# Clearing of the block-diagonal key buffer at attention start-up, and the placement of the LayerNorm step in the attention walk

A Trainium2 kernel in raw Bass, reviewed for correctness before it was run.

## The reference

~~~python
import numpy as np
import jax
import jax.numpy as jnp
def _softmax(x, axis=-1):
    return jax.nn.softmax(x, axis=axis)
def _gelu(x):
    return jax.nn.gelu(x, approximate=True)
def _silu(x):
    return jax.nn.silu(x)
def _sigmoid(x):
    return jax.nn.sigmoid(x)
def _layernorm(x, axis=-1, eps=1e-05):
    m = jnp.mean(x, axis=axis, keepdims=True)
    v = jnp.var(x, axis=axis, keepdims=True)
    return (x - m) / jnp.sqrt(v + eps)
def _scatter_add(tgt, idx, src, axis=0):
    return tgt.at[idx].add(src)
def _segment_sum(src, seg, n):
    return jax.ops.segment_sum(src, seg, n)
kernel_name = 'mk_xattn_ffn_d2_seqx_r8_aa60d1'
def setup_inputs(seed: int=0):
    np.random.seed(seed)
    _w = jnp.asarray
    def _rec_inputs():
        import jax
        import jax.numpy as jnp
        _rk = jax.random.key(seed)
        x = -0.0002928 + 1 * jax.random.normal(jax.random.fold_in(_rk, 1), (64, 128, 128), jnp.float32)
        _lenS = 128 - jax.random.randint(jax.random.fold_in(_rk, 7), (64,), 0, max(1, 128 // 4) + 1, jnp.int32)
        _lenS2 = 77 - jax.random.randint(jax.random.fold_in(_rk, 8), (64,), 0, max(1, 77 // 4) + 1, jnp.int32)
        _ctx_1024P = jax.random.normal(jax.random.fold_in(_rk, 11), (64, 16, 128), jnp.float32)
        _ctx_1024c = jax.random.dirichlet(jax.random.fold_in(_rk, 511), 0.3 * jnp.ones((16,), jnp.float32), (64, 77))
        _ctx_1024t = jnp.einsum('bsk,bkd->bsd', _ctx_1024c, _ctx_1024P)
        _ctx_1024t = _ctx_1024t * jax.lax.rsqrt(jnp.mean(jnp.square(_ctx_1024t)) + 1e-12) * 0.953939
        ctx_1024 = -1.39393e-06 + 0.999914 * (_ctx_1024t + 0.3 * jax.random.normal(jax.random.fold_in(_rk, 611), (64, 77, 128), jnp.float32))
        _validS = jnp.arange(128)[None, :] < _lenS[:, None]
        _validS2 = jnp.arange(77)[None, :] < _lenS2[:, None]
        _causal = jnp.tril(jnp.ones((128, 128), dtype=bool))
        mask_BxSxS2_bk1 = jnp.broadcast_to(_validS2[:, None, :], (64, 128, 77))
        return (x, ctx_1024, mask_BxSxS2_bk1)
    x, ctx_1024, mask_BxSxS2_bk1 = _rec_inputs()
    def _L0_xattn_setup():
        import jax, jax.numpy as jnp
        import numpy as np
        DIM = 128
        NUM_HEADS = 16
        HEAD_DIM = DIM // NUM_HEADS
        SCALE = HEAD_DIM ** (-0.5)
        key = jax.random.key(seed)
        ks = jax.random.split(key, 8)
        B, QL, KL = (2, 256, 256)
        s = DIM ** (-0.5)
        return {'q': jax.random.normal(ks[0], (B, QL, DIM), jnp.float32), 'k': jax.random.normal(ks[1], (B, KL, DIM), jnp.float32), 'v': jax.random.normal(ks[2], (B, KL, DIM), jnp.float32), 'Wq': jax.random.normal(ks[3], (DIM, DIM), jnp.float32) * s, 'Wk': jax.random.normal(ks[4], (DIM, DIM), jnp.float32) * s, 'Wv': jax.random.normal(ks[5], (DIM, DIM), jnp.float32) * s, 'Wo': jax.random.normal(ks[6], (DIM, DIM), jnp.float32) * s, 'bo': jax.random.normal(ks[7], (DIM,), jnp.float32) * 0.02}
    _L0_xattn_all = _L0_xattn_setup()
    _L0_xattn_in = {k: v for k, v in _L0_xattn_all.items() if k in ('Wq', 'Wk', 'Wv', 'Wo', 'bo')}
    del _L0_xattn_all
    def _L0_ffn_setup():
        import jax, jax.numpy as jnp
        import numpy as np
        TEMPERATURE = 0.5
        CAPACITY_FACTOR = 1.25
        TOP_K = 1
        key = jax.random.key(seed)
        ks = jax.random.split(key, 5)
        B, S, D, H, E = (4, 256, 128, 256, 8)
        s = 0.02
        return {'x': jax.random.normal(ks[0], (B, S, D), jnp.float32), 'gate_w': jax.random.normal(ks[1], (E, D), jnp.float32) * s, 'gate_b': jnp.zeros((E,), jnp.float32), 'rms_w': jnp.ones((E,), jnp.float32), 'w1': jax.random.normal(ks[2], (E, D, H), jnp.float32) * s, 'b1': jnp.zeros((E, H), jnp.float32), 'w2': jax.random.normal(ks[3], (E, H, D), jnp.float32) * s, 'b2': jnp.zeros((E, D), jnp.float32)}
    _L0_ffn_all = _L0_ffn_setup()
    _L0_ffn_in = {k: v for k, v in _L0_ffn_all.items() if k in ('gate_w', 'gate_b', 'rms_w', 'w1', 'b1', 'w2', 'b2')}
    del _L0_ffn_all
    def _L1_xattn_setup():
        import jax, jax.numpy as jnp
        import numpy as np
        DIM = 128
        HEADS = 16
        DIM_HEAD = 64
        INNER = HEADS * DIM_HEAD
        B, N = (2, 256)
        key = jax.random.key(seed)
        ks = jax.random.split(key, 8)
        q = jax.random.normal(ks[0], (B, N, DIM), dtype=jnp.float32)
        k = jax.random.normal(ks[1], (B, N, DIM), dtype=jnp.float32)
        v = jax.random.normal(ks[2], (B, N, DIM), dtype=jnp.float32)
        causal = jnp.triu(jnp.ones((N, N), dtype=jnp.bool_), k=1)
        mask = jnp.broadcast_to(causal, (B, N, N))
        s = 0.02
        Wq = jax.random.normal(ks[3], (DIM, INNER), dtype=jnp.float32) * s
        Wk = jax.random.normal(ks[4], (DIM, INNER), dtype=jnp.float32) * s
        Wv = jax.random.normal(ks[5], (DIM, INNER), dtype=jnp.float32) * s
        Wo = jax.random.normal(ks[6], (INNER, DIM), dtype=jnp.float32) * s
        bo = jnp.zeros((DIM,), dtype=jnp.float32)
        return {'q': q, 'k': k, 'v': v, 'mask': mask, 'Wq': Wq, 'Wk': Wk, 'Wv': Wv, 'Wo': Wo, 'bo': bo}
    _L1_xattn_all = _L1_xattn_setup()
    _L1_xattn_in = {k: v for k, v in _L1_xattn_all.items() if k in ('Wq', 'Wk', 'Wv', 'Wo', 'bo')}
    del _L1_xattn_all
    def _L1_ffn_setup():
        import jax, jax.numpy as jnp
        import numpy as np
        DIM = 128
        HIDDEN = 512
        N_EXPERTS = 8
        K = 2
        TEMP = 1.0
        def _expert_ffn(xf, wa, ba, wb, bb):
            h = xf @ wa.T + ba
            h1, h2 = jnp.split(h, 2, axis=-1)
            h = jax.nn.silu(h1) * h2
            return h @ wb.T + bb
        key = jax.random.key(seed)
        ks = jax.random.split(key, 7)
        s = 0.02
        x = jax.random.normal(ks[0], (4, 256, DIM), dtype=jnp.float32)
        router_w = jax.random.normal(ks[1], (N_EXPERTS, DIM), dtype=jnp.float32) * s
        router_b = jnp.zeros((N_EXPERTS,), dtype=jnp.float32)
        w1 = jax.random.normal(ks[2], (N_EXPERTS, 2 * HIDDEN, DIM), dtype=jnp.float32) * s
        b1 = jnp.zeros((N_EXPERTS, 2 * HIDDEN), dtype=jnp.float32)
        w2 = jax.random.normal(ks[3], (N_EXPERTS, DIM, HIDDEN), dtype=jnp.float32) * s
        b2 = jnp.zeros((N_EXPERTS, DIM), dtype=jnp.float32)
        return {'x': x, 'router_w': router_w, 'router_b': router_b, 'w1': w1, 'b1': b1, 'w2': w2, 'b2': b2}
    _L1_ffn_all = _L1_ffn_setup()
    _L1_ffn_in = {k: v for k, v in _L1_ffn_all.items() if k in ('router_w', 'router_b', 'w1', 'b1', 'w2', 'b2')}
    del _L1_ffn_all
    return {'x': x, 'ctx_1024': ctx_1024, 'mask_BxSxS2_bk1': mask_BxSxS2_bk1, 'L0_xattn_Wq': _L0_xattn_in['Wq'], 'L0_xattn_Wk': _L0_xattn_in['Wk'], 'L0_xattn_Wv': _L0_xattn_in['Wv'], 'L0_xattn_Wo': _L0_xattn_in['Wo'], 'L0_xattn_bo': _L0_xattn_in['bo'], 'L0_ffn_gate_w': _L0_ffn_in['gate_w'], 'L0_ffn_gate_b': _L0_ffn_in['gate_b'], 'L0_ffn_rms_w': _L0_ffn_in['rms_w'], 'L0_ffn_w1': _L0_ffn_in['w1'], 'L0_ffn_b1': _L0_ffn_in['b1'], 'L0_ffn_w2': _L0_ffn_in['w2'], 'L0_ffn_b2': _L0_ffn_in['b2'], 'L1_xattn_Wq': _L1_xattn_in['Wq'], 'L1_xattn_Wk': _L1_xattn_in['Wk'], 'L1_xattn_Wv': _L1_xattn_in['Wv'], 'L1_xattn_Wo': _L1_xattn_in['Wo'], 'L1_xattn_bo': _L1_xattn_in['bo'], 'L1_ffn_router_w': _L1_ffn_in['router_w'], 'L1_ffn_router_b': _L1_ffn_in['router_b'], 'L1_ffn_w1': _L1_ffn_in['w1'], 'L1_ffn_b1': _L1_ffn_in['b1'], 'L1_ffn_w2': _L1_ffn_in['w2'], 'L1_ffn_b2': _L1_ffn_in['b2']}
def reference(x, ctx_1024, mask_BxSxS2_bk1, L0_xattn_Wq, L0_xattn_Wk, L0_xattn_Wv, L0_xattn_Wo, L0_xattn_bo, L0_ffn_gate_w, L0_ffn_gate_b, L0_ffn_rms_w, L0_ffn_w1, L0_ffn_b1, L0_ffn_w2, L0_ffn_b2, L1_xattn_Wq, L1_xattn_Wk, L1_xattn_Wv, L1_xattn_Wo, L1_xattn_bo, L1_ffn_router_w, L1_ffn_router_b, L1_ffn_w1, L1_ffn_b1, L1_ffn_w2, L1_ffn_b2):
    import jax
    import jax.numpy as jnp
    def _L0_xattn_ref(q, k, v, Wq, Wk, Wv, Wo, bo):
        import jax, jax.numpy as jnp
        import numpy as np
        DIM = 128
        NUM_HEADS = 16
        HEAD_DIM = DIM // NUM_HEADS
        SCALE = HEAD_DIM ** (-0.5)
        B, QL, _ = q.shape
        KL = k.shape[1]
        qh = (q @ Wq.T).reshape(B, QL, NUM_HEADS, HEAD_DIM)
        kh = (k @ Wk.T).reshape(B, KL, NUM_HEADS, HEAD_DIM)
        vh = (v @ Wv.T).reshape(B, KL, NUM_HEADS, HEAD_DIM)
        attn = jnp.einsum('bnhc,bmhc->bhnm', qh, kh) * SCALE
        attn = jax.nn.softmax(attn, axis=-1)
        out = jnp.einsum('bhnm,bmhc->bnhc', attn, vh).reshape(B, QL, DIM)
        return out @ Wo.T + bo
    def _L0_ffn_ref(x, gate_w, gate_b, rms_w, w1, b1, w2, b2):
        import jax, jax.numpy as jnp
        import numpy as np
        TEMPERATURE = 0.5
        CAPACITY_FACTOR = 1.25
        TOP_K = 1
        B, S, D = x.shape
        E = gate_w.shape[0]
        xf = x.reshape(-1, D)
        N = xf.shape[0]
        logits = xf @ gate_w.T + gate_b
        eps = jnp.finfo(logits.dtype).eps
        ms = jnp.mean(logits * logits, axis=-1, keepdims=True)
        logits = logits * jax.lax.rsqrt(ms + eps) * rms_w
        gates = jax.nn.softmax(logits / TEMPERATURE, axis=-1)
        g, idx = jax.lax.top_k(gates, TOP_K)
        g, idx = (g[:, 0], idx[:, 0])
        capacity = min(int(np.ceil(N * TOP_K / E * CAPACITY_FACTOR)), N)
        counts = jnp.zeros((E,), jnp.int32).at[idx].add(1)
        active = (counts > 0) & (capacity >= 1)
        mask = active[idx].astype(gates.dtype)
        masked = g * mask
        norm_g = masked / (masked + 1e-06)
        h = jax.nn.gelu(jnp.einsum('nd,edh->neh', xf, w1) + b1, approximate=False)
        y = jnp.einsum('neh,ehd->ned', h, w2) + b2
        out = (y * norm_g[:, None, None]).sum(axis=1)
        return out.reshape(B, S, D)
    def _L1_xattn_ref(q, k, v, mask, Wq, Wk, Wv, Wo, bo):
        import jax, jax.numpy as jnp
        import numpy as np
        DIM = 128
        HEADS = 16
        DIM_HEAD = 64
        INNER = HEADS * DIM_HEAD
        B, N = (2, 256)
        h, d = (HEADS, DIM_HEAD)
        scale = d ** (-0.5)
        b, n, _ = q.shape
        def heads_split(x):
            return x.reshape(b, -1, h, d).transpose(0, 2, 1, 3)
        qh = heads_split(q @ Wq)
        kh = heads_split(k @ Wk)
        vh = heads_split(v @ Wv)
        dots = jnp.einsum('bhid,bhjd->bhij', qh, kh) * scale
        mask_value = -jnp.finfo(dots.dtype).max
        dots = jnp.where(mask[:, None, :, :], mask_value, dots)
        attn = jax.nn.softmax(dots, axis=-1)
        out = jnp.einsum('bhij,bhjd->bhid', attn, vh)
        out = out.transpose(0, 2, 1, 3).reshape(b, n, h * d)
        out = out @ Wo + bo
        return out
    def _L1_ffn_ref(x, router_w, router_b, w1, b1, w2, b2):
        import jax, jax.numpy as jnp
        import numpy as np
        DIM = 128
        HIDDEN = 512
        N_EXPERTS = 8
        K = 2
        TEMP = 1.0
        def _expert_ffn(xf, wa, ba, wb, bb):
            h = xf @ wa.T + ba
            h1, h2 = jnp.split(h, 2, axis=-1)
            h = jax.nn.silu(h1) * h2
            return h @ wb.T + bb
        b, t, d = x.shape
        logits = (x @ router_w.T + router_b) / TEMP
        topk_val, topk_idx = jax.lax.top_k(logits, K)
        weights = jax.nn.softmax(topk_val, axis=-1)
        xf = x.reshape(-1, d)
        outs = jax.vmap(_expert_ffn, in_axes=(None, 0, 0, 0, 0))(xf, w1, b1, w2, b2)
        outs = jnp.transpose(outs, (1, 0, 2))
        idx = topk_idx.reshape(-1, K)
        gathered = jnp.take_along_axis(outs, idx[:, :, None], axis=1)
        combined = (gathered * weights.reshape(-1, K, 1)).sum(axis=1)
        return combined.reshape(b, t, d)
    x = x + _L0_xattn_ref(_layernorm(x, axis=-1), ctx_1024, ctx_1024, L0_xattn_Wq, L0_xattn_Wk, L0_xattn_Wv, L0_xattn_Wo, L0_xattn_bo)
    x = x + _L0_ffn_ref(_layernorm(x, axis=-1), L0_ffn_gate_w, L0_ffn_gate_b, L0_ffn_rms_w, L0_ffn_w1, L0_ffn_b1, L0_ffn_w2, L0_ffn_b2)
    x = x + _L1_xattn_ref(_layernorm(x, axis=-1), ctx_1024, ctx_1024, mask_BxSxS2_bk1, L1_xattn_Wq, L1_xattn_Wk, L1_xattn_Wv, L1_xattn_Wo, L1_xattn_bo)
    x = x + _L1_ffn_ref(_layernorm(x, axis=-1), L1_ffn_router_w, L1_ffn_router_b, L1_ffn_w1, L1_ffn_b1, L1_ffn_w2, L1_ffn_b2)
    return x
_drawn_inputs = setup_inputs
def setup_inputs(seed=0):
    import zlib
    import numpy as np
    out = dict(_drawn_inputs(seed))
    spreads = {'L0_ffn_gate_b': (0.0, 2.0),
     'L0_ffn_rms_w': (1.0, 0.6),
     'L0_ffn_b1': (0.0, 0.1),
     'L0_ffn_b2': (0.0, 0.1),
     'L1_xattn_bo': (0.0, 0.1),
     'L1_ffn_router_b': (0.0, 0.1),
     'L1_ffn_b1': (0.0, 0.8),
     'L1_ffn_b2': (0.0, 0.484)}
    factors = {'L0_xattn_bo': 2.952,
     'L0_ffn_gate_w': 64.0,
     'L1_xattn_Wq': 8.0,
     'L1_xattn_Wk': 8.0,
     'L1_ffn_w1': 6.839,
     'L1_ffn_w2': 6.717}
    for name, (base, spread) in spreads.items():
        noise = np.random.default_rng([zlib.crc32(name.encode()), seed]).standard_normal(out[name].shape)
        drawn = base * np.exp(spread * noise) if base else spread * noise
        out[name] = jnp.asarray(drawn.astype(out[name].dtype))
    for name, factor in factors.items():
        out[name] = (out[name] * factor).astype(out[name].dtype)
    return out
~~~

## The kernel before

This version passed the check below.

Parts that the change does not touch are left out, as marked.

~~~python
from contextlib import ExitStack
import concourse.bass as bass
from concourse import mybir
F32 = mybir.dt.float32
F32R = mybir.dt.float32r
BF16 = mybir.dt.bfloat16
U8 = mybir.dt.uint8
ALU = mybir.AluOpType
ACT = mybir.ActivationFunctionType
AX = mybir.AxisListType
P = 128
NB = 64
KL = 77
NH = 16
GB = 4
NG = NB // GB
UH = 8
UPG = 2 * GB
EPS = 1e-5
NE = 8
RB = 4
MASKED = -3.3895313892515355e38
def need(eng, sem, value):
    if not (isinstance(value, int) and value <= 0):
        eng.wait_ge(sem, value)
def split(nc, hi, lo, full, sem, at):
# ... lines 27 to 34 left out
class Constants:
    def __init__(self, nc, ctx, ident_in):
        def sb(name, shape, dt):
            return ctx.enter_context(nc.sbuf_tensor(name, shape, dt))
# ... lines 39 to 41 left out
        ident_loaded = ctx.enter_context(nc.semaphore("ident_loaded"))
        const_made = ctx.enter_context(nc.semaphore("const_made"))
        self.passed = ctx.enter_context(nc.semaphore("passed"))
# ... lines 45 to 55 left out
def wait_apart(eng, const, sem, value):
    need(eng, sem, value)
    if not isinstance(value, int):
        eng.sem_inc(const.passed, 1)
class Norm:
# ... lines 61 to 79 left out
    def scaling(self, dve, g):
        dve.wait_ge(self.rstd_done, g + 1)
        for j in range(GB):
            self.nc.vector.tensor_scalar(self.xn[:, j, :], self.X[:, g * GB + j, :], self.mv[:, j, 0:1],
                                    self.rstd[:, j:j + 1], ALU.subtract, ALU.mult).then_inc(self.xn_done, 1)
    def on_pool(self, pool, g):
        pool.wait_ge(self.step, (g + 1) * (2 * GB + 1))
        self.nc.gpsimd.tensor_tensor(self.rstd[:], self.ve[:], self.const.minus_half[:, 0:GB],
                                     ALU.pow).then_inc(self.rstd_done, 1)
def attention(nc, const, X, MV, layer, x_in, ctx_in, mask_in, wq, wk, wv, wo, bo, signs):
    small = layer == 0
    DH = 8 if small else 64
    INNER = NH * DH
    SCALE = float(DH) ** -0.5
    VW = DH + 1
    QC = 4 if small else 8
    KW = GB * KL
    KBW = 4 * KL if small else 2 * KL
    CPB = 1 if small else 2
    NV = 1 if small else 2 * GB
    OC = INNER // P
    OH = 8 if small else 4
    SQ = 4 if small else 2
    tag = f"L{layer}_"
    FRONT = [("xt", 0), ("ct", 0)] + [("k", c) for c in range(QC)] + [("q", c) for c in range(QC)] \
# ... lines 105 to 118 left out
    TAIL = sum(len(tail_of(t)) for t in range(2 * UPG))
    BODY = 2 * (len(FRONT) + UPG * (UH // OH) + TAIL)
    assert BODY % RB == 0
    with ExitStack() as ctx:
        def sb(name, shape, dt):
            return ctx.enter_context(nc.sbuf_tensor(tag + name, shape, dt))
        def sem(name):
            return ctx.enter_context(nc.semaphore(tag + name))
        S = ctx.enter_context(nc.psum_tensor(tag + "S", [P, 2, 512], F32))
        PT = ctx.enter_context(nc.psum_tensor(tag + "PT", [P, 2, 512], F32))
        R = ctx.enter_context(nc.psum_tensor(tag + "R", [P, RB, 512], F32))
        WQ = [sb(f"WQ{i}", [P, QC * P], F32R) for i in range(2)]
        WK = [sb(f"WK{i}", [P, QC * P], F32R) for i in range(2)]
        WV = [sb(f"WV{i}", [P, INNER], F32R) for i in range(2)]
        WO = [sb(f"WO{i}", [P, OC * P], F32R) for i in range(2)]
# ... lines 134 to 138 left out
        QD = F32R if small else F32
        qT = sb("qT", [P, 2, QC, GB * P], QD)
        kbd = sb("kbd", [P, 2, QC, GB, KBW], QD)
        Sm = sb("Sm", [P, 2, UH, KL], F32)
        if small:
# ... lines 144 to 147 left out
        else:
            mk = sb("mk", [P, 2, GB, KL], U8)
            mb = sb("mb", [P, 2, GB, KL], BF16)
            raw = kbd[:].rearrange("p a c b k -> p (a c b k)")
        V = sb("V", [KL, 2, GB, NH, VW], F32)
        nmax = sb("nmax", [P, 2, UH], F32)
        PTs = sb("PTs", [KL, 2, 2, 512], F32)
        rden = sb("rden", [P, 2, OH], F32)
        O = sb("O", [P, 2, GB, NH, DH] if small else [P, 2, UH, DH], F32)
        OT = [sb(f"OT{i}", [P, max(1, OC // 2), SQ * P], F32R) for i in range(2)]
# ... lines 158 to 161 left out
        prepared = sem("prepared")
        ready = sem("ready")
        x_loaded = [sem(f"x_loaded{i}") for i in range(2)]
        ctx_loaded = sem("ctx_loaded")
# ... lines 166 to 182 left out
        new_stats = sem("new_stats")
        mv_done = sem("mv_done")
        Vrows = V[:].rearrange("p a b h w -> p a (b h) w")
        ring_base = [0]
        def walk(eng, do, exp_after_transposes=False):
            job = [0]
            ring_base[0] = 0
            def take():
                job[0] += 1
                return (job[0] - 1) % RB, ring_base[0] + (job[0] - 1) // RB, job[0] - 1
            def tail(t, g, par):
                for kind, c in tail_of(t):
                    do.tail(kind, c, g, par, take())
            def pair(h, first, last):
                for par in range(2):
                    for st in range(UPG):
                        g, u = 2 * h + par, (2 * h + par) * UPG + st
                        final = last and par == 1
                        nst, npar = (st + 1) % UPG, (par + (st + 1) // UPG) % 2
                        more = not (final and st == UPG - 1)
                        if more and not exp_after_transposes:
                            do.scores(u + 1, nst, npar, g + 1 if nst == 0 else g)
                        do.transposes(u, st)
                        if more and exp_after_transposes:
                            do.scores(u + 1, nst, npar, g + 1 if nst == 0 else g)
                        if st < UPG - 1 and not final:
                            for kind, c in front_of(st):
                                do.front(kind, c, g + 1, 1 - par, h + par, take())
                        if st == UPG - 1 and not last:
                            for kind, c in front_of(st):
                                do.front(kind, c, g + 2, par, h + 1, take())
                        if not (first and par == 0):
                            tail(st + UPG, g - 1, 1 - par)
                        tail(st, g, par)
                        if not small:
                            for cc in range(UH // OH):
                                do.values(u, st, par, cc, take())
                        elif not (first and par == 0 and st == 0):
                            for cc in range(UH // OH):
                                do.values(u - 1, (st - 1) % UPG, par if st else 1 - par, cc, take())
                        if st == 4 and not last:
                            do.norm(g + 2, par, h + 1)
                        if st == UPG - 2 and not last:
                            do.scaling(g + 2)
            do.norm(0, 0, 0)
            do.scaling(0)
            for kind, c in FRONT:
                do.front(kind, c, 0, 0, 0, take())
            do.scores(0, 0, 0, 0)
            do.norm(1, 1, 0)
            do.scaling(1)
            for kind, c in FRONT[:2]:
                do.front(kind, c, 1, 1, 0, take())
            pair(0, True, False)
            with eng.Fori(1, NG // 2 - 1) as h:
                ring_base[0] = (h - 1) * (BODY // RB)
                pair(h, False, False)
            ring_base[0] = (NG // 2 - 3) * (BODY // RB)
            pair(NG // 2 - 1, False, True)
            for t in range(UPG, 2 * UPG):
                tail(t, NG - 1, 1)
                if t == UPG and small:
                    for cc in range(UH // OH):
                        do.values(NG * UPG - 1, UPG - 1, 1, cc, take())
        YT = sum(kind == "yt" for t in range(2 * UPG) for kind, _ in tail_of(t))
        OTJ = sum(kind == "ot" for t in range(2 * UPG) for kind, _ in tail_of(t))
        def ot_job(bank):
            return R[:, bank, :].rearrange("p (c t) -> p c t", t=P)
        def ot_slot(part, c):
            if small:
                return part[:, 0, :].rearrange("p (c t) -> p c t", t=P)
            return part[:, :, (c % 2) * P:(c % 2 + 1) * P]
        with nc.Block() as block:
            @block.sync
            def _(sp):
                for t, w in enumerate((wq, wk, wv, wo)):
                    dst = raw[:, t * INNER:(t + 1) * INNER]
                    if t == 3 and not small:
                        dst = dst.rearrange("p (c d) -> p c d", c=OC)
                        w = w.rearrange("(c p) d -> p c d", p=P)
                    sp.dma_start(dst, w).then_inc(w_loaded, 16)
                sp.dma_start(bo_col[:], bo.unsqueeze(1)).then_inc(w_loaded, 16)
                if small:
                    sp.dma_start(sgn[:], signs).then_inc(w_loaded, 16)
                def load(g, par):
                    if x_in is not None:
                        sp.dma_start(X[:, bass.ds(g * GB, GB), :],
                                     x_in[bass.ds(g * GB, GB)].rearrange("b s d -> s b d")
                                     ).then_inc(x_loaded[par], 16)
                    if not small:
                        wait_apart(sp, const, mask_done, g - 1)
                        sp.dma_start(mk[:, par], mask_in[bass.ds(g * GB, GB)].rearrange("b s k -> s b k")
                                     ).then_inc(mask_loaded[par], 16)
                    wait_apart(sp, const, ct_hi, g)
                    sp.dma_start(cx[:], ctx_in[bass.ds(g * GB, GB)].rearrange("b k d -> k b d")
                                 ).then_inc(ctx_loaded, 16)
                load(0, 0)
                load(1, 1)
                with sp.Fori(1, NG // 2) as h:
                    for par in range(2):
                        load(2 * h + par, par)
            @block.gpsimd
            def _(pool):
                class do:
                    @staticmethod
                    def front(kind, c, g, par, h, job):
                        bank, n, _ = job
                        if kind == "ct" and not small:
                            pool.wait_ge(mask_loaded[par], 16 * h + 16)
                            wait_apart(pool, const, s_full, UPG * (g - 1))
                            nc.gpsimd.tensor_scalar(mb[:, par], mk[:, par], MASKED, None,
                                                    ALU.mult).then_inc(mask_done, 1)
                        if kind == "k" and small:
                            wait_apart(pool, const, ring_done[bank], n + 1)
                            for r in range(4):
                                rows = slice(32 * r, 32 * r + 32)
                                nc.gpsimd.tensor_copy(
                                    kbd[rows, par, c, :, r * KL:(r + 1) * KL],
                                    kst[rows, c, :].rearrange("p (b k) -> p b k", b=GB)).then_inc(kbd_done, 1)
                    @staticmethod
                    def norm(g, par, h):
                        if small:
                            need(pool, kbd_done, 4 * QC * g)
                        norm.on_pool(pool, g)
                    scaling = scores = transposes = values = tail = staticmethod(lambda *a: None)
                pool.wait_ge(ready, 2)
                walk(pool, do)
            @block.scalar
            def _(act):
                class do:
                    @staticmethod
                    def front(kind, c, g, par, h, job):
                        bank, n, _ = job
                        if kind == "q" and not small:
                            return
                        act.wait_ge(ring_full[bank], n + 1)
                        if kind == "xt":
                            nc.scalar.copy(xT[0][:], R[:, bank, :]).then_inc(xt_hi, 1)
                        elif kind == "ct":
                            nc.scalar.copy(cT[0][:], R[:, bank, 0:KW]).then_inc(ct_hi, 1)
                        elif kind == "q":
                            nc.scalar.copy(rounded[:, bank, :], R[:, bank, :]).then_inc(qk_hi, 1)
                        elif kind == "k" and small:
                            nc.scalar.copy(rounded[:, bank, 0:KW], R[:, bank, 0:KW]).then_inc(qk_hi, 1)
                        elif kind == "k":
                            for r in range(2):
                                rows = slice(64 * r, 64 * r + 64)
                                last = nc.scalar.copy(kbd[rows, par, c, :, r * KL:(r + 1) * KL],
                                                      R[rows, bank, 0:KW].rearrange("p (b k) -> p b k", b=GB))
                            last.then_inc(ring_done[bank], 1)
                        elif small:
                            nc.scalar.copy(Vrows[:, par, :, 0:DH],
                                           R[0:KL, bank, :].rearrange("p (h w) -> p h w", w=DH)
                                           ).then_inc(ring_done[bank], 1)
                        else:
                            nc.scalar.copy(Vrows[:, par, UH * c:UH * (c + 1), 0:DH],
                                           R[0:KL, bank, :].rearrange("p (h w) -> p h w", w=DH)
                                           ).then_inc(ring_done[bank], 1)
                    @staticmethod
                    def scores(u, st, par, g):
                        act.wait_ge(sub_done, u + 1)
                        s = Sm[:, st % 2].rearrange("p h k -> p (h k)")
                        nc.scalar.activation(s, s, ACT.Exp, scale=SCALE).then_inc(exp_done, 1)
                    @staticmethod
                    def transposes(u, st):
                        for cc in range(2):
                            act.wait_ge(pt_full, 2 * u + cc + 1)
                            nc.scalar.copy(PTs[:, st % 2, cc, :], PT[0:KL, cc, :]).then_inc(pt_done, 1)
                    @staticmethod
                    def tail(kind, c, g, par, job):
                        bank, n, _ = job
                        if kind == "yt" or (kind == "y" and c % 2):
                            return
                        act.wait_ge(ring_full[bank], n + 1)
                        if kind == "ot":
                            nc.scalar.copy(ot_slot(OT[0], c), ot_job(bank)).then_inc(ot_hi, 1)
                        else:
                            nc.scalar.activation(yT[:], R[:, bank, 0:SQ * P], ACT.Identity, bias=bo_col[:]
                                                 ).then_inc(ring_done[bank], 1)
                    values = norm = scaling = staticmethod(lambda *a: None)
                act.wait_ge(ready, 2)
                walk(act, do, exp_after_transposes=True)
            @block.vector
            def _(dve):
                dve.wait_ge(w_loaded, (6 if small else 5) * 16)
                at = 0
                if small:
                    tmp = qT[:].rearrange("p a c t -> p (a c t)")
                    for W, t, lows in ((WQ, 0, (0, 0, 1, 1)), (WK, 1, (0, 1, 0, 1))):
                        parts = [tmp[:, (2 * t + i) * P:(2 * t + i + 1) * P] for i in range(2)]
                        at = split(nc, parts[0], parts[1], raw[:, t * INNER:(t + 1) * INNER], prepared, at)
                        dve.wait_ge(prepared, at)
                        for i in range(2):
                            for dup in range(4):
                                nc.vector.tensor_scalar(
                                    W[i][:].rearrange("p (h k c) -> p h k c", k=4, c=DH)[:, :, dup, :],
                                    parts[i].bitcast(F32).rearrange("p (h c) -> p h c", c=DH),
                                    -1.0 if lows[dup] else 1.0, None, ALU.mult).then_inc(prepared, 1)
                                at += 1
                    todo = ((WV, 2), (WO, 3))
                else:
                    todo = ((WQ, 0), (WK, 1), (WV, 2), (WO, 3))
                for W, t in todo:
                    at = split(nc, W[0][:], W[1][:], raw[:, t * INNER:(t + 1) * INNER], prepared, at)
                dve.wait_ge(prepared, at)
                nc.vector.memset(kbd[:].rearrange("p a c b k -> p (a c b k)").bitcast(F32), 0.0).then_inc(ready, 1)
                nc.vector.memset(V[:].rearrange("p a b h w -> p (a b h) w")[:, :, DH:VW], 1.0).then_inc(ready, 1)
                dve.wait_ge(ready, 2)
                class do:
                    @staticmethod
                    def front(kind, c, g, par, h, job):
                        bank, n, _ = job
                        if kind == "xt":
                            dve.wait_ge(xt_hi, g + 1)
                            nc.vector.tensor_tensor(xT[1][:], R[:, bank, :], xT[0][:].bitcast(F32),
                                                    ALU.subtract).then_inc(ring_done[bank], 1)
                        elif kind == "ct":
                            dve.wait_ge(ct_hi, g + 1)
                            nc.vector.tensor_tensor(cT[1][:], R[:, bank, 0:KW], cT[0][:].bitcast(F32),
                                                    ALU.subtract).then_inc(ring_done[bank], 1)
                        elif kind == "q" and small:
                            dve.wait_ge(qk_hi, 2 * QC * g + QC + c + 1)
                            nc.vector.scalar_tensor_tensor(qT[:, par, c, :], R[:, bank, :], sgn[:, 0:1],
                                                           rounded[:, bank, :].bitcast(F32), ALU.mult,
                                                           ALU.subtract).then_inc(ring_done[bank], 1)
                        elif kind == "q":
                            dve.wait_ge(ring_full[bank], n + 1)
                            nc.vector.tensor_copy(qT[:, par, c, :], R[:, bank, :]).then_inc(ring_done[bank], 1)
                        elif kind == "k" and small:
                            dve.wait_ge(qk_hi, 2 * QC * g + c + 1)
                            need(dve, kbd_done, 4 * (QC * (g - 1) + c + 1))
                            nc.vector.scalar_tensor_tensor(kst[:, c, :], R[:, bank, 0:KW], sgn[:, 1:2],
                                                           rounded[:, bank, 0:KW].bitcast(F32), ALU.mult,
                                                           ALU.subtract).then_inc(ring_done[bank], 1)
                    @staticmethod
                    def norm(g, par, h):
                        if x_in is not None:
                            dve.wait_ge(x_loaded[par], 16 * h + 16)
                        norm.statistics(dve, g)
                    @staticmethod
                    def scaling(g):
                        norm.scaling(dve, g)
                    @staticmethod
                    def scores(u, st, par, g):
                        dve.wait_ge(s_full, u + 1)
                        s = S[:, :, 0:4 * KL].rearrange("p b (h k) -> p b h k", h=4)
                        nc.vector.tensor_reduce(nmax[:, st % 2, :].rearrange("p (b h) -> p b h", b=2), s,
                                                AX.X, ALU.max).then_inc(max_done, 1)
# ... lines 431 to 480 left out
            def _(pe):
# ... lines 482 to 488 left out
                class do:
# ... lines 490 to 524 left out
                    def scores(u, st, par, g):
# ... lines 526 to 533 left out
                        for b in range(2):
                            if not small:
                                pe.matmul(S[:, b, 0:4 * KL], const.ident_bf[:],
                                          mb[:, par, j, :].unsqueeze(1).to_broadcast([P, 4, KL]),
                                          start=True, stop=False, skip_group_check=True)
                            for i in range(CPB):
                                c = (2 * half + b) * CPB + i
                                last = pe.matmul(S[:, b, i * KBW:(i + 1) * KBW],
                                                 qT[:, par, c, j * P:(j + 1) * P], kbd[:, par, c, j, :],
                                                 start=small, stop=True, skip_group_check=not small)
                        last.then_inc(s_full, 1)
                    @staticmethod
# ... lines 546 to 555 left out
                        seen["o", st, cc] = job[2]
                        need(pe, ring_done[bank], n)
                        pe.wait_ge(pt_done, 2 * u + (cc + 1) * OH // 4)
                        if st == 0 and cc == 0:
                            wait_jobs(bank, *[("v", c) for c in range(max(0, NV - RB), NV)])
                        j, half = place(st)
                        wide = UH if small else 1
                        for k in (range(OH - 1, -1, -1) if small and half else range(OH)):
                            slot = cc * OH + k
                            head = UH * half + slot - (wide - 1) * half
                            last = pe.matmul(R[:, bank, k * VW:(k + wide) * VW],
                                             PTs[:, st % 2, slot // 4, slot % 4 * P:(slot % 4 + 1) * P],
                                             V[:, par, j, head:head + wide, :].rearrange("p h w -> p (h w)"),
                                             start=True, stop=True)
                        last.then_inc(ring_full[bank], 1)
                    @staticmethod
                    def tail(kind, c, g, par, job):
                        bank, n, _ = job
                        seen[kind, c] = job[2]
                        need(pe, ring_done[bank], n)
                        if kind == "ot":
                            wait_jobs(bank, *([("o", UPG - 1, 0)] if small else [("o", c, 0), ("o", c, 1)]))
                            for k in range(4):
                                o = O[:, par, k] if small else O[:, c % 2, 2 * k:2 * k + 2]
                                last = pe.transpose(R[:, bank, k * P:(k + 1) * P],
                                                    o.rearrange("p h w -> p (h w)"), const.ident[:])
                        elif kind == "y":
                            jobs = [("ot", 0)] if small else [("ot", 2 * c), ("ot", 2 * c + 1)]
                            wait_jobs(bank, *(jobs + ([("y", c - 1)] if c % 2 else [])))
                            chunks = [0] if small else range(c % 2 * 4, c % 2 * 4 + 4)
                            for k, ch in enumerate(chunks):
                                last = passes(nc, R[:, bank, 0:SQ * P], [W[:, ch * P:(ch + 1) * P] for W in WO],
                                              [x[:, k, :] for x in OT], start=k == 0, stop=k == len(chunks) - 1)
                        else:
                            wait_jobs(bank, ("y", 0 if small else 2 * c + 1))
                            for k in range(SQ):
                                last = pe.transpose(R[:, bank, k * P:(k + 1) * P], yT[:, k * P:(k + 1) * P],
                                                    const.ident[:])
                        last.then_inc(ring_full[bank], 1)
                    norm = scaling = staticmethod(lambda *a: None)
                pe.wait_ge(ready, 2)
                walk(pe, do)
def normalise_all(nc, const, X, MV, layer, XT, LG, gate_w, gate_b):
    tag = f"N{layer}_"
    with ExitStack() as ctx:
        def sb(name, shape, dt):
            return ctx.enter_context(nc.sbuf_tensor(tag + name, shape, dt))
        def sem(name):
            return ctx.enter_context(nc.semaphore(tag + name))
        T = ctx.enter_context(nc.psum_tensor(tag + "T", [P, 2, 512], F32))
        L = ctx.enter_context(nc.psum_tensor(tag + "L", [P, 2, 512], F32))
        U = ctx.enter_context(nc.psum_tensor(tag + "U", [P, 2, 512], F32))
        ve = sb("ve", [P, NB], F32)
        rstd = sb("rstd", [P, NB], F32)
        xn = sb("xn", [P, 2, GB, P], F32)
        gw_raw = sb("gw_raw", [P, P], F32)
        GW = [sb(f"GW{i}", [P, P], F32R) for i in range(2)]
        gb = sb("gb", [NE, 1], F32)
        lgT = sb("lgT", [NE, 2, 512], F32)
        ve_done = sem("ve_done")
        rstd_done = sem("rstd_done")
        cleared = sem("cleared")
        gate_loaded = sem("gate_loaded")
        prepared = sem("prepared")
        xn_done = sem("xn_done")
        t_full = sem("t_full")
        hi_done = sem("hi_done")
        lo_done = sem("lo_done")
        l_full = sem("l_full")
        l_done = sem("l_done")
        u_full = sem("u_full")
        u_done = sem("u_done")
        def walk(eng, do):
            do.tiles(0, 0)
            for g in range(3):
                do.tiles(g + 1, (g + 1) % 2)
                do.logits(g, g % 2)
            with eng.Fori(2, NG // 2) as h:
                do.tiles(2 * h, 0)
                do.logits(2 * h - 1, 1)
                do.tiles(2 * h + 1, 1)
                do.logits(2 * h, 0)
            do.rest()
        with nc.Block() as block:
            @block.sync
            def _(sp):
                sp.wait_ge(cleared, 1)
                sp.dma_start(gw_raw[:, 0:NE], gate_w).then_inc(gate_loaded, 16)
                sp.dma_start(gb[:], gate_b.unsqueeze(1)).then_inc(gate_loaded, 16)
            @block.gpsimd
            def _(pool):
                pool.wait_ge(ve_done, 1)
                for g in range(NG):
                    cols = slice(g * GB, (g + 1) * GB)
                    nc.gpsimd.tensor_tensor(rstd[:, cols], ve[:, cols], const.minus_half[:, cols],
                                            ALU.pow).then_inc(rstd_done, 1)
            @block.vector
            def _(dve):
# ... lines 654 to 663 left out
                class do:
                    @staticmethod
                    def tiles(g, par):
                        dve.wait_ge(rstd_done, g + 1)
                        need(dve, t_full, g - 1)
                        for j in range(GB):
                            t = g * GB + j
                            nc.vector.tensor_scalar(xn[:, par, j, :], X[:, t, :], MV[:, t, 0:1],
                                                    rstd[:, bass.ds(t, 1)], ALU.subtract,
                                                    ALU.mult).then_inc(xn_done, 1)
                        if not isinstance(g, int) or g:
                            low(g - 1, 1 - par)
                    @staticmethod
                    def logits(g, par):
                        if not isinstance(g, int) or g >= 2:
                            keep(g - 2, par)
                    @staticmethod
# ... lines 681 to 709 left out
            def _(pe):
                class do:
# ... lines 712 to 719 left out
                    def logits(g, par):
                        pe.wait_ge(lo_done, g + 1)
                        passes(nc, L[:, par, :], [W[:] for W in GW],
                               [x[:, bass.ds(g * 512, 512)] for x in XT]).then_inc(l_full, 1)
                        if not isinstance(g, int) or g:
                            turn(g - 1, 1 - par)
                    @staticmethod
# ... lines 727 to 738 left out
def gate_scale(nc, LG, scale, gate_scale_in):
    N = NB * NE
    tag = "G_"
    with ExitStack() as ctx:
        def sb(name, shape):
            return ctx.enter_context(nc.sbuf_tensor(tag + name, shape, F32))
# ... lines 745 to 749 left out
        loaded = ctx.enter_context(nc.semaphore(tag + "loaded"))
        v = ctx.enter_context(nc.semaphore(tag + "v"))
        a = ctx.enter_context(nc.semaphore(tag + "a"))
        q = ctx.enter_context(nc.semaphore(tag + "q"))
        wide = [P, NB, NE]
        with nc.Block() as block:
            @block.sync
            def _(sp):
                sp.dma_start(rw[:], gate_scale_in.partition_broadcast(P)).then_inc(loaded, 16)
            @block.gpsimd
            def _(pool):
                pool.wait_ge(v, 4)
                nc.gpsimd.tensor_tensor(r[:], m[:], half[:], ALU.pow).then_inc(q, 1)
            @block.scalar
            def _(act):
# ... lines 765 to 796 left out
def top2_weights(nc, LG, WT, rank_in):
    tag = "T_"
    with ExitStack() as ctx:
        def sb(name, shape):
            return ctx.enter_context(nc.sbuf_tensor(tag + name, shape, F32))
# ... lines 802 to 807 left out
        loaded = ctx.enter_context(nc.semaphore(tag + "loaded"))
        v = ctx.enter_context(nc.semaphore(tag + "v"))
        a = ctx.enter_context(nc.semaphore(tag + "a"))
# ... lines 811 to 856 left out
def dense_experts(nc, const, X, XT, scale, w1, b1, w2, b2):
    H = 256
    NC = NE * H // P
    BT = 512
    tag = "E0_"
    with ExitStack() as ctx:
        def sb(name, shape, dt):
            return ctx.enter_context(nc.sbuf_tensor(tag + name, shape, dt))
        def sem(name):
            return ctx.enter_context(nc.semaphore(tag + name))
        U = ctx.enter_context(nc.psum_tensor(tag + "U", [P, 4, 512], F32))
        Y = ctx.enter_context(nc.psum_tensor(tag + "Y", [P, 2, 512], F32))
        T = ctx.enter_context(nc.psum_tensor(tag + "T", [P, 2, 512], F32))
# ... lines 870 to 875 left out
        G = sb("G", [P, 4, BT], F32)
        GP = [sb(f"GP{i}", [P, 4, BT], F32R) for i in range(2)]
# ... lines 878 to 888 left out
        def walk(eng, do):
            def pair(h, last):
                for par in range(2):
                    blk = 2 * h + par
                    for c in range(NC):
                        n = blk * NC + c
                        ahead = c + 2 >= NC
                        if not (last and par == 1 and ahead):
                            do.up(n + 2, (c + 2) % NC, blk + 1 if ahead else blk)
                        do.down(n, c, par, blk)
                        if c == 3 and not (isinstance(blk, int) and blk == 0):
                            do.finish(blk - 1, 1 - par)
            do.up(0, 0, 0)
# ... lines 902 to 989 left out
def routed_experts(nc, const, X, XT, WT, w1, b1, w2, b2, out):
    H = 512
    NC = H // P
    BT = 512
    tag = "E1_"
    with ExitStack() as ctx:
        def sb(name, shape, dt):
            return ctx.enter_context(nc.sbuf_tensor(tag + name, shape, dt))
        def sem(name):
            return ctx.enter_context(nc.semaphore(tag + name))
        U = ctx.enter_context(nc.psum_tensor(tag + "U", [P, 3, 2, 512], F32))
        Y = ctx.enter_context(nc.psum_tensor(tag + "Y", [P, 2, 512], F32))
# ... lines 1002 to 1007 left out
        SL = sb("SL", [P, 3, BT], F32)
        G = sb("G", [P, 3, BT], F32)
        GP = [sb(f"GP{i}", [P, 3, BT], F32R) for i in range(2)]
# ... lines 1011 to 1024 left out
        def walk(eng, do):
# ... lines 1026 to 1038 left out
            def blocks(e, ep, blk0, odd, count, first, final):
                for k in range(count * NC):
# ... lines 1041 to 1044 left out
                    do.down(n, slot(k), c, m, par, e, ep)
                    if c == do.finish_at and not first:
                        if isinstance(blk0, int) and blk0 + k // NC == 0:
                            do.finish(m - 1, 1 - par, NG - 1, e - 1)
# ... lines 1049 to 1066 left out
        with nc.Block() as block:
# ... lines 1068 to 1082 left out
            def _(dve):
                class do:
                    finish_at = 3
                    @staticmethod
                    def next_weights(e, ep):
                        pair = (e - ep) // 2 if isinstance(e, int) else None
                        dve.wait_ge(w_loaded[ep], 32 * pair + 32 if pair is not None else 16 * (e - ep) + 32)
                        for i, (W, r) in enumerate(((W1, raw1[:]), (W2, raw2[:].rearrange("p c d -> p (c d)")))):
                            nc.vector.tensor_copy(W[0][:, ep, :], r).then_inc(w_split, 1)
# ... lines 1092 to 1172 left out
def build(nc, a, out):
    with ExitStack() as ctx:
        X = ctx.enter_context(nc.sbuf_tensor("X", [P, NB, P], F32))
        MV = ctx.enter_context(nc.sbuf_tensor("MV", [P, NB, 2], F32))
        const = Constants(nc, ctx, a["identity"])
        for layer in range(2):
# ... lines 1179 to 1182 left out
            with ExitStack() as ffn:
                XT = [ffn.enter_context(nc.sbuf_tensor(f"XT{layer}{i}", [P, NB * P], F32R)) for i in range(2)]
                LG = ffn.enter_context(nc.sbuf_tensor(f"LG{layer}", [P, NB, NE], F32))
                if layer == 0:
                    normalise_all(nc, const, X, MV, 0, XT, LG, a["L0_ffn_gate_w"], a["L0_ffn_gate_b"])
                    scale = ffn.enter_context(nc.sbuf_tensor("scale", [P, NB], F32))
# ... lines 1189 to 1191 left out
                else:
                    normalise_all(nc, const, X, MV, 1, XT, LG, a["L1_ffn_router_w"], a["L1_ffn_router_b"])
                    WT = ffn.enter_context(nc.sbuf_tensor("WT", [P, NB, NE], F32))
# ... lines 1195 to 1197 left out
def kernel(**inputs):
# ... lines 1199 to 1220 left out
    aps = {k: nc.dram_tensor(k, v.shape, mybir.dt.from_np(v.dtype), kind="ExternalInput").ap() for k, v in a.items()}
    out = nc.dram_tensor("out", (NB, P, P), F32, kind="ExternalOutput").ap()
# ... lines 1223 to 1226 left out
~~~

## The change

The start-up memset of `kbd` runs as one long Vector instruction behind the weight preparation. The change cuts it into two halves by parity: GpSimd clears half 1 at once, and Vector clears half 0, early in layer 0 and after the weight split in layer 1, where the raw weights sit in the same buffer. The `ready` semaphore now counts three memsets instead of two. In layer 0 the LayerNorm statistics for group g+2 also move from step 4 to step 5, to balance Vector and GpSimd work.

~~~diff
--- before.py
+++ after.py
@@ -219,9 +219,9 @@
                                 do.values(u, st, par, cc, take())
                         elif not (first and par == 0 and st == 0):
                             for cc in range(UH // OH):
                                 do.values(u - 1, (st - 1) % UPG, par if st else 1 - par, cc, take())
-                        if st == 4 and not last:
+                        if st == (5 if small else 4) and not last:
                             do.norm(g + 2, par, h + 1)
                         if st == UPG - 2 and not last:
                             do.scaling(g + 2)
             do.norm(0, 0, 0)
@@ -251,8 +251,10 @@
         def ot_slot(part, c):
             if small:
                 return part[:, 0, :].rearrange("p (c t) -> p c t", t=P)
             return part[:, :, (c % 2) * P:(c % 2 + 1) * P]
+        def zero_keys(engine, par):
+            engine.memset(kbd[:, par].rearrange("p c b k -> p (c b k)").bitcast(F32), 0.0).then_inc(ready, 1)
         with nc.Block() as block:
             @block.sync
             def _(sp):
                 for t, w in enumerate((wq, wk, wv, wo)):
@@ -304,9 +306,10 @@
                         if small:
                             need(pool, kbd_done, 4 * QC * g)
                         norm.on_pool(pool, g)
                     scaling = scores = transposes = values = tail = staticmethod(lambda *a: None)
-                pool.wait_ge(ready, 2)
+                zero_keys(nc.gpsimd, 1)
+                pool.wait_ge(ready, 3)
                 walk(pool, do)
             @block.scalar
             def _(act):
                 class do:
@@ -359,12 +362,14 @@
                         else:
                             nc.scalar.activation(yT[:], R[:, bank, 0:SQ * P], ACT.Identity, bias=bo_col[:]
                                                  ).then_inc(ring_done[bank], 1)
                     values = norm = scaling = staticmethod(lambda *a: None)
-                act.wait_ge(ready, 2)
+                act.wait_ge(ready, 3)
                 walk(act, do, exp_after_transposes=True)
             @block.vector
             def _(dve):
+                if small:
+                    zero_keys(nc.vector, 0)
                 dve.wait_ge(w_loaded, (6 if small else 5) * 16)
                 at = 0
                 if small:
                     tmp = qT[:].rearrange("p a c t -> p (a c t)")
@@ -384,11 +389,12 @@
                     todo = ((WQ, 0), (WK, 1), (WV, 2), (WO, 3))
                 for W, t in todo:
                     at = split(nc, W[0][:], W[1][:], raw[:, t * INNER:(t + 1) * INNER], prepared, at)
                 dve.wait_ge(prepared, at)
-                nc.vector.memset(kbd[:].rearrange("p a c b k -> p (a c b k)").bitcast(F32), 0.0).then_inc(ready, 1)
+                if not small:
+                    zero_keys(nc.vector, 0)
                 nc.vector.memset(V[:].rearrange("p a b h w -> p (a b h) w")[:, :, DH:VW], 1.0).then_inc(ready, 1)
-                dve.wait_ge(ready, 2)
+                dve.wait_ge(ready, 3)
                 class do:
                     @staticmethod
                     def front(kind, c, g, par, h, job):
                         bank, n, _ = job
@@ -592,9 +598,9 @@
                                 last = pe.transpose(R[:, bank, k * P:(k + 1) * P], yT[:, k * P:(k + 1) * P],
                                                     const.ident[:])
                         last.then_inc(ring_full[bank], 1)
                     norm = scaling = staticmethod(lambda *a: None)
-                pe.wait_ge(ready, 2)
+                pe.wait_ge(ready, 3)
                 walk(pe, do)
 def normalise_all(nc, const, X, MV, layer, XT, LG, gate_w, gate_b):
     tag = f"N{layer}_"
     with ExitStack() as ctx:
~~~

## The check

The check is the build for the chip, then a run in the instruction-level simulator with its race detector on. The run must end, and the outputs must be finite and agree with the reference within bounds. The ways it can end:

A. it passes
B. a data race: two accesses to the same memory (SBUF, PSUM or DRAM) that nothing orders, a PSUM bank conflict among them
C. a semaphore race: a wait that different increments can meet, or an increment or clear that is not ordered with a wait and can change what the wait sees
D. deadlock or hang: instructions wait on each other for ever, whether the build finds the cycle, the simulator stops, or the run times out
E. NaN or inf turns up in an output or on the way
F. wrong values: finite, but they differ from the reference by more than the check allows
G. a read of memory that was never written or still holds another tile's data, or an access out of bounds
H. the build refuses the kernel: no space, an operand or instruction that the hardware rules do not allow, or a check of the builder such as low-precision accumulation
I. the chip stops the program with an error

## The review, before the run

**`kbd` against the raw weights, layer 1.** This is the riskiest overlap, because `raw = kbd[:].rearrange("p a c b k -> p (a c b k)")` makes the weight DMAs land inside `kbd`. GpSimd now clears half 1 without waiting for those DMAs or for the split.
- With QC=8, GB=4 and KBW=2·77=154, one half is 8·4·154 = 4928 elements.
- The four weights take 4·INNER = 4096 elements, columns 0..4095. Half 1 starts at 4928, so the two never meet.
- Half 0 does contain `raw`. There Vector clears it only after `dve.wait_ge(w_loaded, ...)` and `dve.wait_ge(prepared, at)`, so the DMA writes and the split reads are finished.

**`kbd`, layer 0.** Vector clears half 0 before it waits on `w_loaded`, so `raw` must not lie in `kbd` here. The small branch that defines `raw` is not shown. The `kbd` alias is assigned only in the `else`, and layer 0's `kbd` is F32R, while `raw` is consumed as F32 without a bitcast. The scratch `tmp` lies in `qT`. A separate buffer is by far the likelier reading. This unseen line deserves the least trust.

**Coverage.** `kbd[:, par]` has dims p, c, b, k, and the rearrange flattens c, b, k contiguously. Parities 0 and 1 are each cleared exactly once in both layers, so PE finds no unwritten off-diagonal blocks. The F32 bitcast of the memset is the form that the old version used.

**`ready`.** There are three increments: the GpSimd memset, the Vector half and the ones column of `V`. Pool, ACT, DVE and PE all wait for 3. As 3 is the total, no partial combination from two engines can satisfy a wait. No loop increments it. GpSimd reaches its memset with no prior wait, so no cycle forms.

**Later writers and readers of `kbd`.** In layer 0 the Pool copies follow `pool.wait_ge(ready, 3)`. That matters because the Trainium skill's GPSIMD Engine Reference says consecutive Pool instructions are no barrier between the cores. In layer 1 ACT writes the diagonals after its own wait. PE starts its walk after `ready` 3.

**Memory reused from earlier blocks.** GpSimd now writes at the very start of the layer 1 block. SP already issued its weight DMAs into recycled SBUF there with no wait, and `gate_scale` does the same, so the boundary between blocks must already order such accesses.

**Moved `do.norm`.** Pool, ACT, DVE and PE share `walk`, so each moves the call together. It takes no ring job, so bank numbers and `ring_done`/`ring_full` counts stay the same.
- Pool waits for `kbd_done` at 4·QC·(g+2) = 16(g+2), its own copies for groups 0..g+1. The old version met this by step 4, and no key job of g+2 comes before step 5, so the count is still reachable and exact.
- Pool then waits for `step` at (g+3)·9, which the Vector statistics raise in step 5.
- `do.scaling(g + 2)` remains at step 6, after the norm, and waits for `rstd_done` g+3. Pool needs nothing from Vector beyond step 5 to raise it.
- `xt` for g+2 is at step 7, so `xn` is still written before PE transposes it. The previous readers of `xn` finished a group earlier.

**`x_loaded`.** SP issues X for g+2 only after `ct_hi` shows group g done. In PE order `ct` follows `xt`, which needs scaling and thus Vector's `x_loaded` wait for g. One DMA per parity semaphore is outstanding, as before.

**WAR on `ve`, `mv`, `rstd`.** The statistics for g+2 still follow the scaling of g+1, which waited for the pow that reads `ve`. A later norm widens that gap. Statistics of g+2 read X tiles that no tail writes then.

**Build and numerics.** There are no new tensors, semaphores or PSUM uses. GpSimd touches SBUF only. The arithmetic is unchanged.

Chances: A 91%, B 4%, C 1%, D 1.5%, E 0.3%, F 0.7%, G 0.5%, H 0.8%, I 0.2%.

Forecast: A

## The result

The version passed the check.

## Which parts matter

Each of these was run through the same check:

- the change without its part at lines 308 to 308 (from `pool.wait_ge(ready, 2)`) of the kernel before: deadlocked ("DeadlockException: Deadlock detected! / simulate(): machine quiescent with 17 timeline(s) still parked — deadlock: /   core 0 I-142: parked on SemWait { wait: SyncWait { sync_type: semaphore, id: 103, ant_name: Some("L0_ln_step"), wait_mode: sem_ge_imm, wait_value: Some(9), wait_reg: None }, receive_overhead_ns: 35 }")
- the change without its part at lines 388 to 596 (from `nc.vector.memset(kbd[:].rearrange("p a c b k -> p (a c b k)").bitcast(`) of the kernel before: failed with a data race ("RaceCondition: Single-core race (core 0) / WRITE(L0_kbd) without proper synchronization with prior op WRITE(L0_kbd) which is Pool instruction #5, but this WRITE is only synchronized with Pool instructions through #4. / Prior Instruction I-140 :  PL Memset out=[dt.float32@L0_kbd_set+4928:[[9856, 128], [1, 4928]]] mode=Const constant=0  update:S[L0_ready]++1")

## Why

**Who clears which half, and how all engines learn of it.** `zero_keys(nc.gpsimd, 1)` clears parity 1 and `zero_keys(nc.vector, 0)` clears parity 0. In layer 0 a half holds 4·4·308 = 4928 elements. In layer 1 it holds 8·4·154 = 4928. The two memsets share no byte, so they need no order between them.

A run shows how much that depends on the split of ownership. With Vector's memset over the whole `kbd` restored, and the Vector and PE waits back at 2, the check failed with a data race. The tool named the earlier write as a Pool memset at `L0_kbd_set+4928` with pattern `[[9856, 128], [1, 4928]]`, which is exactly half 1. The memset over the whole of `kbd` writes that range again, and nothing orders it after Pool.

**The count of `ready`.** Each layer makes three increments: Pool's half, Vector's half, and the ones column of `V`. Pool, ACT, Vector and PE all wait for 3. Since 3 is the total, passing the wait means all three memsets are complete, in whatever order they finish.

A run without the Pool hunk shows the other side. Pool keeps `pool.wait_ge(ready, 2)` and makes no memset, so `ready` stops at 2 while Vector, ACT and PE wait for 3. In code order Pool passes its wait, enters `do.norm(0, 0, 0)` and parks on `pool.wait_ge(self.step, (g + 1) * (2 * GB + 1))`, which is 9. Vector would raise that semaphore in `norm.statistics`, but it stands earlier, at `dve.wait_ge(ready, 3)`. Pool therefore waits for Vector, and Vector waits for an increment that no instruction makes. The tool's line names `L0_ln_step` with value 9.

A single wait left at 2 would have been subtler in layer 0. Pool's half and Vector's half are both cleared early, so `ready` can reach 2 before the weights are split and before the ones of `V` are written. That slip alone was not run.

**Raw weights in layer 1.** There `raw` is `kbd` itself. The four weights take 4·1024 = 4096 elements and half 1 starts at 4928, so Pool need not wait for the weights. Half 0 does hold the weights. Vector clears it only after `dve.wait_ge(w_loaded, ...)` and `dve.wait_ge(prepared, at)`. Clearing half 0 early in layer 1, or giving it to Pool without a wait, would put the memset beside the weight DMAs. Neither was run.

**Raw weights in layer 0.** Vector clears half 0 before its `w_loaded` wait. If `raw` lay in `kbd` there, the memset and SP's DMAs would touch the same bytes unordered. The changed version passed with the race detector on, so they do not.

**The moved `do.norm`.** Pool, ACT, Vector and PE take the same `walk`, and `norm` takes no ring job, so bank numbers and counts stay as they were. At step 5 Pool waits for `kbd_done` at 16(g+2), its own copies for groups up to g+1. The old step 4 already met that count, and the key jobs of g+2 come later. `do.scaling(g + 2)` still follows at step 6. A norm placed after step 6 would leave Vector waiting in `scaling` for a `rstd_done` increment whose statistics come later on Vector's own path. That was not run.

**What is not settled.** No run separates the moved norm from the rest, so nothing shows that it is needed or that it saves time. The gain from splitting the memset is not shown either.

## On a chip

The pass shows no time on a chip, so whether GpSimd's clearing overlaps usefully with Vector's weight preparation stays open; no chip run is shown. The Trainium skill's page on SBUF says GpSimd and Vector share a port pair that one of them can hold for a whole instruction, which can cost time but bears on none of the orderings above.

## The review in hindsight

The forecast was right. Two steps decided it. One was the count "As 3 is the total, no partial combination from two engines can satisfy a wait". The other was the size comparison of 4096 against 4928, which frees Pool from waiting for the layer 1 weight DMAs. The two partial runs bear out the count and the ownership of the halves.

One reason in the review is incomplete. It says the Pool copies need `pool.wait_ge(ready, 3)` because consecutive Pool instructions are no barrier between cores. The page states that hazard for an instruction reading partitions that a different core wrote. Here the memset covers all partitions, and each copy goes from `kst[rows, ...]` to `kbd[rows, ...]`, so it overwrites what the memset cleared and does not read it; an overwrite needs the order too. The wait puts the copies behind the memsets of both engines: Vector, another engine, clears half 0, and group 0 uses that half. The conclusion stands.

The remark that the previous readers of `xn` "finished a group earlier" quoted no line. It did no harm.

## What to carry to other kernels

When one initialising write is split between engines, check that the parts are disjoint in elements and that no leftover write still covers the whole; the run with the old memset restored raced on exactly the other engine's half. Then recount the shared semaphore and see that each wait asks for the total, because a missing increment here stopped all the engines, and the tool named a wait further on. If the buffer doubles as staging space, compare the staged extent with the start of each part before letting any part go early.
